# A change to a kernel

A Trainium2 kernel in raw Bass. Each change is traced through the code before it is run; then its result is given, and at the end why.

## The inputs

From the reference program:

~~~python
kernel_name = 'mk_decoder_postln_d2_seqx_r8_b80cb1'
~~~

The reference program's inputs, by name, type and shape:

~~~text
x: float32 [8, 128, 256]
ctx_2048: float32 [8, 128, 256]
L0_attn_qkv_w: float32 [768, 256]
L0_attn_qkv_b: float32 [768]
L0_attn_gate_w: float32 [256, 256]
L0_attn_gate_b: float32 [256]
L0_attn_proj_w: float32 [256, 256]
L0_attn_proj_b: float32 [256]
L0_attn_norm_w: float32 [256]
L0_xattn_ssm_kernel: float32 [16, 256]
L0_xattn_D: float32 [16]
L0_ffn_gate_weight: float32 [8, 256]
L0_ffn_gate_up_weights: float32 [8, 352, 256]
L0_ffn_down_weights: float32 [8, 256, 176]
L0_ffn_shared_gate_up: float32 [704, 256]
L0_ffn_shared_down: float32 [256, 352]
L1_attn_Wq: float32 [256, 2048]
L1_attn_bq: float32 [2048]
L1_attn_Wk: float32 [256, 128]
L1_attn_bk: float32 [128]
L1_attn_Wv: float32 [256, 128]
L1_attn_bv: float32 [128]
L1_attn_Wo: float32 [2048, 256]
L1_attn_bo: float32 [256]
L1_xattn_Wq: float32 [256, 256]
L1_xattn_Wk: float32 [256, 256]
L1_xattn_Wv: float32 [256, 256]
L1_ffn_Wr: float32 [256, 1]
L1_ffn_br: float32 [1]
L1_ffn_W1: float32 [256, 1024]
L1_ffn_b1: float32 [1024]
L1_ffn_W2: float32 [1024, 256]
L1_ffn_b2: float32 [256]
~~~

## The kernel

This version passes the check below. Parts that the changes do not touch are left out, as marked.

~~~python
from contextlib import ExitStack
import numpy as np
import concourse.bass as bass
from concourse import mybir
ALU = mybir.AluOpType
ACT = mybir.ActivationFunctionType
AX = mybir.AxisListType
F32 = mybir.dt.float32
BF16 = mybir.dt.bfloat16
U32 = mybir.dt.uint32
I32 = mybir.dt.int32
P = 128
B, T, C = 8, 128, 256
KC = C // P
PAIRS = B // 2
LN_EPS = 1e-5
RMS_EPS = 1e-6
QMAX = 127.0
TINY = 1e-5
ROUND = 12582912.0
H0, D0 = 16, 16
HS, DS = 16, 8
NE, FE = 8, 176
# ... lines 24 to 27 left out
H2, D2 = 32, 8
DFF = 1024
NFF = DFF // P
# ... lines 31 to 37 stand in the diff
for _name, _width in CONSTS.items():
    CONST_AT[_name] = (_at, _at + _width)
    _at += _width
NCONST = _at
def build(nc, a):
    ctx = ExitStack()
    with ctx:
        def sb(name, shape, dt=F32):
            return ctx.enter_context(nc.sbuf_tensor(name, shape, dt))
        def sem(name):
            return ctx.enter_context(nc.semaphore(name))
# ... lines 49 to 51 left out
        def bank(p, k):
            return PS[:, 4 * p + k, :]
        X = sb("X", [P, B, C])
        const = sb("const", [P, NCONST])
        ident_bf = sb("ident_bf", [P, P], BF16)
# ... lines 57 to 62 left out
        qkv_sign = signs[:, 0:KC * 3 * C // 2].bitcast(BF16).rearrange("p (k n) -> p k n", k=KC)
        proj_sign = signs[:, KC * 3 * C // 2:].bitcast(BF16).rearrange("p (k n) -> p k n", k=KC)
        CT = sb("CT", [P, 2, KC, P])
        proj_b = CT[:, 0, :, :].rearrange("p k t -> p (k t)")
        norm_w = CT[:, 1, :, :].rearrange("p k t -> p (k t)")
# ... lines 68 to 71 left out
        qkv_b = down[:, B * C:B * C + 3 * C]
        big = sb("big", [P, 2 * B * HS * DS * DS])
        Y = big[:, :].rearrange("p (l b n) -> p l b n", l=2, b=B)
# ... lines 75 to 92 left out
        Xc = sb("Xc", [P, 2, C])
        R = sb("R", [P, 2, C])
        XT = sb("XT", [P, 2, KC, P])
        WK = [sb(f"WK{i}", [P, 2, 2048]) for i in range(4)]
        xq = sb("xq", [P, 2, C], BF16)
        xqT = sb("xqT", [P, 2, KC, P], BF16)
        st = sb("st", [P, 2, 6])
# ... lines 100 to 105 stand in the diff
        rec = sb("rec", [P, 2, 64])
        msq = sb("msq", [P, 2, 64])
        rms = sb("rms", [P, 2, 64])
        wsc = sb("wsc", [P, 4])
        d_skip = sb("d_skip", [P, HS])
        lg = sb("lg", [P, 2, NE])
# ... lines 112 to 118 left out
        def cst(name, n=None):
            lo, hi = CONST_AT[name]
            return const[:, lo:hi if n is None else lo + n]
        ident = cst("ident")
        ones = cst("ones")
        const_in = sem("const_in")
        w0_in, w1_in, w2_in, w3_in, w4_in, w5_in = (sem(f"w{i}_in") for i in range(6))
        bf_made = sem("bf_made")
        pads_clear = sem("pads_clear")
        w_abs, w_abs_sum, w_scaled, w_signed = (sem(n) for n in ("w_abs", "w_abs_sum", "w_scaled", "w_signed"))
# ... lines 129 to 140 stand in the diff
            "E": "xT xT_sb qkv sq pad qkT qkT_sb s exp oT oT_sb o",
            "F": "rest logit diag row rank keep ew esum w pick gath gath_sb up gelu down ol pickT pickT_sb back resid stats rstd out",
        }
        S = {f"{stage}_{n}": sem(f"{stage}_{n}") for stage, text in names.items() for n in text.split()}
        def nth(j, p, per=1, k=1, before=0):
            return j * (2 * per) + (p * per + k + before)
        def staggered(eng, turn):
            turn((0, 0), None)
            turn((0, 1), (0, 0))
            with eng.Fori(1, PAIRS) as j:
# ... lines 151 to 156 stand in the diff
             "pick": w[:, 2048:3072].rearrange("p (b n) -> p b n", b=B),
             "pickT": w[:, 3072:4096].rearrange("p (b n) -> p b n", b=B)}
        w = WK[1][:, :, :].rearrange("p a b -> p (a b)")
        F["R"] = w[:, 0:2048].rearrange("p (b n) -> p b n", b=B)
# ... lines 161 to 169 left out
        HEADS_A_TURN = HS // PAIRS
# ... lines 171 to 173 left out
        def head(j, c, before=0):
# ... lines 175 to 180 left out
        def qk_products(eng, p, half):
            qkv = WK[0][:, p, 0:3 * C].rearrange("p (n h d) -> p n h d", n=3, h=H0)
            hs = slice(half * H0 // 2, (half + 1) * H0 // 2)
            return eng.tensor_tensor(WK[1 + half][:, p, :].rearrange("p (h g d) -> p h g d", h=H0 // 2, g=H0),
                                     qkv[:, 0, hs, :].unsqueeze(2).broadcast_to([P, H0 // 2, H0, D0]),
                                     qkv[:, 1, :, :].unsqueeze(1).broadcast_to([P, H0 // 2, H0, D0]), ALU.mult)
        def pv_products(eng, p, half):
            e = probs(p).rearrange("p (h g) -> p h g", h=H0)
            v = WK[0][:, p, 2 * C:3 * C].rearrange("p (g d) -> p d g", g=H0)
            hs = slice(half * H0 // 2, (half + 1) * H0 // 2)
# ... lines 191 to 196 stand in the diff
            return WK[2][:, p, i * 512:(i + 1) * 512]
        late2 = gu_w[:, :, :].rearrange("p k n -> p (k n)")
        def ET(p, i):
# ... lines 200 to 206 left out
        def _(sp):
            sp.dma_start(const[:, :], a["const"]).then_inc(const_in, 16)
            sp.dma_start(ctxT, a["ctxT"]).then_inc(const_in, 16)
            sp.dma_start(d_skip[:, :], rows("d_skip", HS)).then_inc(const_in, 16)
            for dst, src in ((qkv_w, a["qkv_w"]), (proj_w, a["proj_w"]),
                             (qkv_b, rows("qkv_b", 3 * C)), (proj_b, rows("proj_b", C)),
                             (norm_w, rows("norm_w", C))):
                sp.dma_start(dst, src).then_inc(w0_in, 16)
            for p in range(2):
                sp.sem_inc(x_free[p], 1)
            for s in range(5):
                if s == 1:
                    for dst, src in ((gu_w[:, :, :], a["gu_w"]), (w2, a["w2"])):
                        sp.dma_start(dst, src).then_inc(w2_in, 16)
                    sp.wait_ge(S["A_deq"], B)
                    sp.wait_ge(conv_kv, HS)
                    sp.dma_start(down_w, a["down_w"]).then_inc(w2_in, 16)
                if s == 2:
                    sp.wait_ge(S["B_g"], 2 * B)
                    for dst, src in ((wq, a["wq"]), (wkv, a["wkv"]), (wo, a["wo"]), (bq, rows("bq", H1 * D1)),
                                     (bkv, rows("bkv", 2 * D1)), (bo, rows("bo", C))):
                        sp.dma_start(dst, src).then_inc(w3_in, 16)
                    for dst, src in ((xwq, a["xwq"]), (xwkv, a["xwkv"])):
                        sp.dma_start(dst, src).then_inc(w4_in, 16)
                    for dst, src in ((wr, rows("wr", C)), (br, rows("br", 1)), (b1, a["b1"]),
                                     (w1, a["w1"]), (b2, rows("b2", C))):
                        sp.dma_start(dst, src).then_inc(w5_in, 16)
                with sp.Fori(PAIRS * s + 1, PAIRS * (s + 1) + 1) as n:
                    for p in range(2):
                        b = n * 2 + (p - 2 * PAIRS * s - 2)
                        if s:
                            sp.wait_ge(normed, n * 2 + (p - 2 * PAIRS * s - 2 + 1 + B * (s - 1) + 2))
                            src = X[:, b, :]
                        else:
# ... lines 241 to 248 stand in the diff
                        if s == 4:
                            sp.wait_ge(S["E_qkv"], n * 2 + (p - 2 * PAIRS * s - 2 + 1))
                            sp.dma_start(CT[:, p, :, :], a["ctxT"][:, b, :, :]).then_inc(ctx_in[p], 16)
            for b in range(B):
                sp.wait_ge(S["F_out"], b + 1)
                sp.dma_start(a["out"][b, :, :], X[:, b, :]).then_inc(S["F_rest"], 16)
# ... lines 255 to 261 stand in the diff
                pool.drain()
                pool.tensor_tensor(rstd[:, p, :], ve[:, p, :], cst("minus_half", 1), ALU.pow)
                pool.drain()
                pool.tensor_scalar(R[:, p, :], R[:, p, :], mv[:, p, 0:1], rstd[:, p, :], ALU.subtract, ALU.mult)
                pool.drain()
                pool.tensor_copy(X[:, j * 2 + p, :], R[:, p, :]).then_inc(normed, 1)
            pool.wait_ge(const_in, 48)
            def conv_heads(j, cs):
                for c in cs:
# ... lines 271 to 293 stand in the diff
                    pool.wait_ge(S["C_dl"], nth(*new))
                    pool.tensor_tensor(ex[:, p, :], cst("euler"), dl[:, p, :], ALU.pow).then_inc(S["C_ex"], 1)
                if old:
                    norm_tail(*old, 2)
            staggered(pool, turn)
            def rotate_half(j, p):
                q = WK[0][:, p, :].rearrange("p (h t d) -> p h t d", h=H1, t=2)
                o = WK[1][:, p, :].rearrange("p (h t d) -> p h t d", h=H1, t=2)
                sin = cst("sin").rearrange("p (t d) -> p t d", t=2)
                for i in range(4):
                    pool.wait_ge(S["D_qb"], nth(j, p, 4, i + 1))
                    hs = slice(4 * i, 4 * i + 4)
# ... lines 306 to 309 left out
            def divide(j, p):
                e = WK[1][:, p, :].rearrange("p (h k) -> p h k", h=H1)
                for i in range(4):
                    hs = slice(4 * i, 4 * i + 4)
# ... lines 314 to 316 left out
            def turn(new, old):
                if old:
                    divide(*old)
                if new:
                    rotate_half(*new)
                if old:
                    norm_tail(*old, 3)
# ... lines 324 to 328 left out
            pool.tensor_scalar(F["ve"], F["mv"][:, :, 1], LN_EPS, None, ALU.add)
            pool.drain()
            pool.tensor_tensor(F["rstd"], F["ve"], cst("minus_half", B), ALU.pow).then_inc(S["F_rstd"], 1)
        @block.vector
        def _(dve):
            def ln_stats(j, p, s):
                dve.drain()
                dve.bn_stats(st[:, p, :], R[:, p, :])
                dve.drain()
# ... lines 338 to 344 stand in the diff
                dve.drain()
                dve.reciprocal(sm[:, p, 3:4], sm[:, p, scale:scale + 1])
                dve.tensor_scalar(sm[:, p, scale + 1:scale + 2], sm[:, p, scale:scale + 1], wsc[:, wcol:wcol + 1],
                                  1.0 / QMAX, ALU.mult, ALU.mult)
# ... lines 349 to 355 stand in the diff
            dve.tensor_copy(causal_bf[:, :], cst("causal")).then_inc(bf_made, 1)
            dve.wait_ge(w0_in, 80)
            dve.tensor_reduce(wsc[:, 0:1], qkv_w, AX.XY, ALU.add, apply_absolute_value=True)
            dve.tensor_reduce(wsc[:, 1:2], proj_w, AX.XY, ALU.add, apply_absolute_value=True).then_inc(w_abs, 1)
            dve.wait_ge(w_abs_sum, 1)
            dve.tensor_scalar(wsc[:, 2:3], bank(1, 3)[:, 0:1], 1.0 / (3 * C * C), TINY, ALU.mult, ALU.max)
            dve.tensor_scalar(wsc[:, 3:4], bank(1, 3)[:, 1:2], 1.0 / (C * C), TINY, ALU.mult, ALU.max)
            dve.drain()
            def conv_taps(j, cs):
                for c in cs:
# ... lines 366 to 443 stand in the diff
                return bank(p, e % 4)[:, n - 2 * FE:n]
            def route(j, p):
                dve.wait_ge(S["C_gu"], nth(j, p, NU, 1))
# ... lines 447 to 450 left out
                dve.tensor_scalar(dl[:, p, :], lg[:, p, :], top[:, p, 0:1], None, ALU.subtract).then_inc(S["C_dl"], 1)
# ... lines 452 to 460 left out
                dve.tensor_copy(R[:, p, :], Xc[:, p, :]).then_inc(x_free[p], 1)
# ... lines 462 to 478 left out
            def residual(j, p):
                dve.wait_ge(S["C_y"], nth(j, p))
                dve.tensor_tensor(R[:, p, :], bank(p, 0)[:, 0:C], R[:, p, :], ALU.add)
                ln_stats(j, p, 2)
            def turn(new, old):
                if new:
                    route(*new)
                if old:
                    residual(*old)
                if new:
                    activate(*new)
            staggered(dve, turn)
            dve.wait_ge(w3_in, 96)
            def bias(j, p):
# ... lines 493 to 495 left out
                sin = cst("sin")
                dve.wait_ge(S["D_kv"], nth(j, p))
                dve.tensor_tensor(k, bank(p, 0)[:, 0:2 * D1], bkv, ALU.add).then_inc(S["D_kvb"], 1)
# ... lines 499 to 506 left out
                dve.tensor_tensor(R[:, p, :], Xc[:, p, :], bo, ALU.add).then_inc(x_free[p], 1)
                for i in range(4):
                    dve.wait_ge(S["D_q"], nth(j, p, 4, i + 1))
                    dve.tensor_tensor(q[:, i * 512:(i + 1) * 512], bank(p, (i + 1) % 4), bq[:, i * 512:(i + 1) * 512],
                                      ALU.add).then_inc(S["D_qb"], 1)
# ... lines 512 to 519 left out
            def row_max(j, p):
                for i in range(4):
                    hs = slice(4 * i, 4 * i + 4)
# ... lines 523 to 526 left out
            def one_over_sum(j, p):
                for i in range(4):
                    hs = slice(4 * i, 4 * i + 4)
# ... lines 530 to 539 left out
            def residual(j, p):
                dve.wait_ge(S["D_y"], nth(j, p))
                dve.tensor_tensor(R[:, p, :], bank(p, 1)[:, 0:C], R[:, p, :], ALU.add)
                ln_stats(j, p, 3)
            def turn(new, old):
# ... lines 545 to 591 left out
            def residual(j, p):
                dve.wait_ge(S["E_o"], nth(j, p))
                o = PS[:, 4 * p + 2:4 * p + 4, :].rearrange("p k (h d) -> p (k h) d", d=PAD)
                dve.reciprocal(rec[:, p, 0:H2], o[:, :, D2])
                dve.drain()
                att = WK[3][:, p, H2 * PAD:H2 * PAD + C]
                dve.tensor_tensor(att.rearrange("p (h d) -> p h d", d=D2), o[:, :, 0:D2],
                                  rec[:, p, 0:H2].unsqueeze(2).broadcast_to([P, H2, D2]), ALU.mult)
                dve.drain()
                dve.tensor_tensor(R[:, p, :], R[:, p, :], att, ALU.add)
                ln_stats(j, p, 4)
            def turn(new, old):
                if new:
                    normalise_qk(*new)
                if old:
                    residual(*old)
            staggered(dve, turn)
            dve.wait_ge(w5_in, 80)
            for b in range(B):
                dve.wait_ge(normed, 2 + 4 * B + b + 1)
# ... lines 612 to 630 left out
            dve.tensor_tensor(F["e"], F["logit"], F["max"], ALU.subtract).then_inc(S["F_rank"], 1)
# ... lines 632 to 642 left out
            dve.tensor_tensor(F["e"], F["e"], F["keep"], ALU.mult).then_inc(S["F_keep"], 1)
# ... lines 644 to 647 left out
            dve.tensor_scalar(F["R"], X[:, :, :], 2.0, None, ALU.mult)
# ... lines 649 to 652 left out
            dve.tensor_tensor(F["ol"], PS[:, 6, 0:C], b2, ALU.add).then_inc(S["F_ol"], 1)
            for b in range(B):
                dve.wait_ge(S["F_back"], b + 1)
                dve.scalar_tensor_tensor(F["R"][:, b, :], PS[:, b % 4, 0:C], F["w"][:, b:b + 1],
                                         F["R"][:, b, :], ALU.mult, ALU.add)
# ... lines 658 to 660 left out
                dve.bn_aggr(F["mv"][:, b, :], F["st"][:, b, :]).then_inc(S["F_stats"], 1)
            dve.wait_ge(S["F_rstd"], 1)
            for b in range(B):
                dve.tensor_scalar(X[:, b, :], F["R"][:, b, :], F["mv"][:, b, 0:1], F["rstd"][:, b:b + 1],
                                  ALU.subtract, ALU.mult).then_inc(S["F_out"], 1)
        @block.scalar
        def _(act):
# ... lines 668 to 673 stand in the diff
                        act.wait_ge(conv_half if l == 0 else conv_mm, head(j, c, before=2 * l))
                        copy(Y[:, l, :, :].rearrange("p b (h n) -> p b h n", h=HS)[:, :, j * HEADS_A_TURN + c, :],
                             bank(l, 3).rearrange("p (b n) -> p b n", b=B)).then_inc(conv_out, 1)
# ... lines 677 to 694 stand in the diff
            NU = NE + 1
            def silu(j, p, units):
# ... lines 697 to 710 left out
            def turn(new, old):
                if new:
                    xt_copy(*new, "C")
                if old:
                    copy_aT(*old)
                if new:
                    act.wait_ge(S["C_dl"], nth(*new))
                    silu(*new, range(NU))
            staggered(act, turn)
            def copy_kT(j, p):
                act.wait_ge(S["D_qkT"], nth(j, p, 5, 1))
                copy(WK[3][:, p, 512:512 + P], bank(p, 0)[:, 0:P]).then_inc(S["D_qkT_sb"], 1)
            def copy_qT(j, p):
                for i in range(4):
                    act.wait_ge(S["D_qkT"], nth(j, p, 5, i + 2))
                    copy(WK[2][:, p, i * 512:(i + 1) * 512], bank(p, (i + 1) % 4)).then_inc(S["D_qkT_sb"], 1)
# ... lines 727 to 735 left out
            def copy_pT(j, p):
                for i in range(2):
                    act.wait_ge(S["D_pT"], nth(j, p, 4, i + 1))
                    copy(PT3(p, i), bank(p, i + 1)).then_inc(S["D_pT_sa"], 1)
            def copy_o(j, p):
                for i in range(2):
                    act.wait_ge(S["D_o"], nth(j, p, 4, i + 1))
                    copy(WK[0][:, p, i * 512:(i + 1) * 512], bank(p, i + 1)).then_inc(S["D_o_sa"], 1)
            def turn(new, old):
                if new:
                    xt_copy(*new, "D")
                if old:
                    exponentials(*old)
                if old:
                    copy_pT(*old)
                if new:
                    copy_kT(*new)
                if old:
                    copy_o(*old)
                if new:
                    copy_qT(*new)
            staggered(act, turn)
            act.wait_ge(pads_clear, 1)
            def squares(j, p):
                act.wait_ge(S["E_qkv"], nth(j, p, before=2))
# ... lines 761 to 768 left out
            def exponentials(j, p, rd):
                for n in range(4 * rd, 4 * rd + 4):
                    act.wait_ge(S["E_s"], nth(j, p, 8, n + 1))
                    act.activation(WK[1 + n // 4][:, p, (n % 4) * 512:(n % 4 + 1) * 512], bank(p, n % 4), ACT.Exp,
                                   scale=D2 ** -0.5).then_inc(S["E_exp"], 1)
            def copy_oT(j, p):
                for i in range(2):
                    act.wait_ge(S["E_oT"], nth(j, p, 2, i + 1))
                    copy(OT(p)[:, i * 512:(i + 1) * 512], bank(p, i)).then_inc(S["E_oT_sb"], 1)
            def turn(new, old):
                if new:
                    xt_copy(*new, "E")
                if old:
                    exponentials(*old, 0)
                if new:
                    squares(*new)
                if old:
                    exponentials(*old, 1)
                if new:
                    copy_qkT(*new)
                if old:
                    copy_oT(*old)
# ... lines 791 to 798 left out
            for f in range(NFF):
                act.wait_ge(S["F_up"], f + 1)
                act.activation(F["hid"][:, f, :], PS[:, f % 4, 0:P], ACT.Gelu,
                               bias=b1[:, f:f + 1]).then_inc(S["F_gelu"], 1)
        @block.tensor
        def _(pe):
            def turn_x(j, p, s, stage):
                pe.wait_ge(x_in[p], j * 16 + (s * 64 + 16))
                for k in range(KC):
                    last = pe.transpose(bank(p, 0)[:, k * P:(k + 1) * P], Xc[:, p, k * P:(k + 1) * P], ident)
                last.then_inc(S[f"{stage}_xT"], 1)
            pe.sem_inc(conv_mm, 2)
            pe.sem_inc(S["E_qkv"], 2)
# ... lines 812 to 815 left out
            def conv_heads(j, cs):
                for c in cs:
                    near, far = toep[:, c % 2, 0:P], toep[:, c % 2, P:2 * P]
                    pe.wait_ge(conv_w, head(j, c))
                    pe.wait_ge(conv_kv, head(j, c))
                    pe.wait_ge(conv_out, j * (2 * HEADS_A_TURN) + (2 * c + 1))
                    pe.matmul(bank(0, 3), near, conv_kv_tile(c, 0), start=True, stop=True).then_inc(conv_half, 1)
                    pe.wait_ge(conv_out, j * (2 * HEADS_A_TURN) + (2 * c + 2))
# ... lines 824 to 872 stand in the diff
                for e in units:
                    lo = NE + e * 2 * FE if e else 0
                    hi = NE + (e + 1) * 2 * FE
# ... lines 876 to 903 left out
            def turn(new, old):
                if new:
                    pe.wait_ge(stats, nth(new[0] - 1, new[1], before=2 * B))
                    turn_x(*new, 2, "C")
                if old:
                    transpose_act(*old)
                if new:
                    pe.wait_ge(S["C_xT_sb"], nth(*new))
                    gates(*new, (0,))
                if old:
                    project_down(*old)
                if new:
                    gates(*new, range(1, NE))
                    shared_gates(*new)
# ... lines 918 to 924 left out
            def queries(j, p):
                pe.wait_ge(stats, nth(j - 1, p, before=3 * B))
# ... lines 927 to 933 left out
            def transpose_k(j, p):
                pe.wait_ge(S["D_qb"], nth(j, p, 4, 4))
                pe.transpose(bank(p, 0)[:, 0:P], WK[3][:, p, 0:D1], ident).then_inc(S["D_qkT"], 1)
# ... lines 937 to 966 left out
            def project(j, p):
                for i in range(4):
                    pe.wait_ge(S["D_o_sa" if i < 2 else "D_o_sv"], nth(j, p, 2, i % 2 + 1))
                    for h in range(4 * i, 4 * i + 4):
                        last = pe.matmul(bank(p, 1)[:, 0:C], WK[0][:, p, h * T:(h + 1) * T], wo[:, h, :],
                                         start=(h == 0), stop=(h == H1 - 1))
                last.then_inc(S["D_y"], 1)
            def turn(new, old):
# ... lines 975 to 1035 left out
            def turn(new, old):
# ... lines 1037 to 1087 left out
def constants():
    c = np.zeros((P, NCONST), np.float32)
    def put(name, value):
        c[:, CONST_AT[name][0]:CONST_AT[name][1]] = value
# ... lines 1092 to 1096 left out
    put("causal", np.where(t[None, :] <= t[:, None], 0.0, -1e30))
    inv_freq = (1.0 / np.float32(10000.0) ** (np.arange(0, D1, 2, dtype=np.float32) / np.float32(D1))).astype(np.float32)
    ang = (t.astype(np.float32)[:, None] * inv_freq[None, :]).astype(np.float32)
    put("cos", np.tile(np.cos(ang), (1, 2)))
    put("sin", np.concatenate([-np.sin(ang), np.sin(ang)], axis=1))
# ... lines 1102 to 1107 stand in the diff
def kernel(**inputs):
    import concourse.bacc as _bacc
    from concourse.bass_utils import run_bass_kernel_spmd as _run
# ... lines 1111 to 1152 left out
~~~

## The check

Each version is built for the chip and then run in the instruction-level simulator with its race detector on. The run must end, and the outputs must be finite and agree with the reference within bounds. A version can fail by a data race, a semaphore race, a deadlock, NaN or inf, wrong values, a read of memory that it has not written, or a refusal by the build. The simulator fills memory that was never written with NaN and refuses most reads of bytes that still belong to an earlier tile. The race detector takes semaphore waits and drains, with what follows from them, as order. Queue order serves between TensorE's matmuls and transposes, except in the row-tile case below; on another engine it does not order a compute instruction's write after an earlier compute instruction's read, whatever the distance. It also counts as data races, when nothing orders them, two engines on one PSUM bank and 32-partition quadrant, reads included; two matmuls from different row tiles of one tiling mode into one bank and quadrant; and two Pool instructions in which different Q7 cores both read or both write the same 16 partitions, the cores being counted from each operand's start partition. A wait on an engine's compute instruction covers its earlier compute instructions. Most reads of SBUF or PSUM bytes last written under another tensor's name are refused, padding included.

## Change 1, to the kernel above

~~~diff
--- before.py
+++ after.py
@@ -31,7 +31,7 @@
 TOPK = 16
 PAD = 32
 CONSTS = {"ident": 128, "ones": 128, "before": 128, "iota": 128, "causal": 128, "cos": 128,
-          "sin": 128, "minus_half": 64, "rms_eps": 64, "ln_eps": 1,
+          "sin": 128, "minus_half": 64, "rms_eps": 64, "ln_eps": 1, "minus_one": 1,
           "euler": 8, "first_slot": 8}
 CONST_AT = {}
 _at = 0
@@ -100,6 +100,8 @@
         mv = sb("mv", [P, 2, 2])
         ve = sb("ve", [P, 2, 1])
         rstd = sb("rstd", [P, 2, 1])
+        nmean = sb("nmean", [P, 2, 1])
+        shift = sb("shift", [P, 2, 1])
         sm = sb("sm", [P, 2, 16])
         mx = sb("mx", [P, 2, 16])
         nmx = sb("nmx", [P, 2, 16])
@@ -129,12 +131,13 @@
         x_in = [sem(f"x_in{p}") for p in range(2)]
         x_free = [sem(f"x_free{p}") for p in range(2)]
         stats = sem("stats")
+        ln_scale = sem("ln_scale")
         normed = sem("normed")
         ctx_in = [sem(f"ctx_in{p}") for p in range(2)]
         toep_in = [sem(f"toep_in{p}") for p in range(2)]
         conv_w, conv_kv, conv_half, conv_mm, conv_out = (sem(n) for n in ("conv_w", "conv_kv", "conv_half", "conv_mm", "conv_out"))
         names = {
-            "A": "xq xqT xqT_sb qkv deq qk_hi sub exp pv_lo pv_hi att ss rms xq2 xq2T xq2T_sb y",
+            "A": "xq xqT xqT_sb qkv deq qk_hi sub exp pv_lo pv_hi qk att ss rms xq2 xq2T xq2T_sb y",
             "B": "xT g o",
             "C": "xT xT_sb dl ex cw gu silu act aT aT_sb y",
             "D": "xT xT_sb kv kvb q qb rot half qkT qkT_sb s max exp rsum pn pT pT_sa pT_sv o o_sa o_sv y",
@@ -151,6 +154,14 @@
                 turn((j, 0), (j - 1, 1))
                 turn((j, 1), (j, 0))
             turn(None, (PAIRS - 1, 1))
+        def staggered3(eng, turn):
+            turn((0, 0), None, None)
+            turn((0, 1), (0, 0), None)
+            with eng.Fori(1, PAIRS) as j:
+                turn((j, 0), (j - 1, 1), (j - 1, 0))
+                turn((j, 1), (j, 0), (j - 1, 1))
+            turn(None, (PAIRS - 1, 1), (PAIRS - 1, 0))
+            turn(None, None, (PAIRS - 1, 1))
         w = WK[0][:, :, :].rearrange("p a b -> p (a b)")
         F = {"diag": w[:, 0:1024].rearrange("p (b n) -> p b n", b=B),
              "tmp": w[:, 1024:2048].rearrange("p (b n) -> p b n", b=B),
@@ -191,6 +202,8 @@
             return eng.tensor_tensor(WK[1 + half][:, p, :].rearrange("p (h d g) -> p h d g", h=H0 // 2, d=D0),
                                      e[:, hs, :].unsqueeze(2).broadcast_to([P, H0 // 2, D0, H0]),
                                      v.unsqueeze(1).broadcast_to([P, H0 // 2, D0, H0]), ALU.mult)
+        def att_q(p):
+            return WK[3][:, p, 768:768 + C // 2].bitcast(BF16)
         def probs(p):
             return WK[3][:, p, 0:H0 * H0]
         def PT3(p, i):
@@ -241,8 +254,8 @@
                             src = a["x"][b, :, :]
                         sp.wait_ge(x_free[p], n)
                         sp.dma_start(Xc[:, p, :], src).then_inc(x_in[p], 16)
-                        if s == 0 and p == 1:
-                            for c in range(HEADS_A_TURN):
+                        if s == 0:
+                            for c in (2 * p, 2 * p + 1):
                                 h = n * HEADS_A_TURN + (c - HEADS_A_TURN)
                                 sp.wait_ge(conv_mm, n * HEADS_A_TURN + (c + 1 - HEADS_A_TURN))
                                 sp.dma_start(toep[:, c % 2, :], a["toep"][h, :, :]).then_inc(toep_in[c % 2], 16)
@@ -255,7 +268,6 @@
             sp.wait_ge(S["F_rest"], 16 * B)
         @block.gpsimd
         def _(pool):
-            pool.sem_inc(normed, 2)
             def norm_tail(j, p, s):
                 pool.wait_ge(stats, nth(j, p, before=B * s))
                 pool.tensor_tensor(ve[:, p, :], mv[:, p, 1:2], cst("ln_eps"), ALU.add)
@@ -271,23 +283,38 @@
                     pool.wait_ge(conv_mm, head(j, c))
                     conv_products(pool, j, c, 0)
                     conv_products(pool, j, c, 1).then_inc(conv_kv, 1)
-            with pool.Fori(0, PAIRS) as j:
-                conv_heads(j, (0, 1))
-                for p in range(2):
+            def ln_factors(j, p, s):
+                pool.wait_ge(stats, nth(j, p, before=B * s))
+                pool.tensor_tensor(ve[:, p, :], mv[:, p, 1:2], cst("ln_eps"), ALU.add)
+                pool.tensor_tensor(nmean[:, p, :], mv[:, p, 0:1], cst("minus_one"), ALU.mult)
+                pool.drain()
+                pool.tensor_tensor(rstd[:, p, :], ve[:, p, :], cst("minus_half", 1), ALU.pow)
+                pool.drain()
+                pool.tensor_tensor(shift[:, p, :], nmean[:, p, :], rstd[:, p, :], ALU.mult).then_inc(ln_scale, 1)
+            def turn(new, old, older):
+                if new:
+                    j, p = new
+                    conv_heads(j, (2 * p, 2 * p + 1))
+                if old:
+                    j, p = old
+                    pool.wait_ge(S["A_exp"], nth(j, p))
+                    pv_products(pool, p, 1).then_inc(S["A_pv_hi"], 1)
+                if older:
+                    ln_factors(*older, 0)
+                if new:
+                    j, p = new
                     pool.wait_ge(S["A_deq"], nth(j, p))
                     qk_products(pool, p, 1).then_inc(S["A_qk_hi"], 1)
-                conv_heads(j, (2, 3))
-                for p in range(2):
-                    pool.wait_ge(S["A_exp"], nth(j, p))
-                    pv_products(pool, p, 1).then_inc(S["A_pv_hi"], 1)
-                for p in range(2):
+                if old:
+                    j, p = old
                     pool.wait_ge(S["A_ss"], nth(j, p))
                     pool.tensor_tensor(rms[:, p, 0:1], sm[:, p, 4:5], cst("minus_half", 1), ALU.pow).then_inc(S["A_rms"], 1)
-                for p in range(2):
-                    norm_tail(j, p, 0)
-            with pool.Fori(0, PAIRS) as j:
-                for p in range(2):
-                    norm_tail(j, p, 1)
+            staggered3(pool, turn)
+            def turn(new, old):
+                if old:
+                    ln_factors(*old, 1)
+            staggered(pool, turn)
+            pool.wait_ge(normed, 2 + 2 * B)
             def turn(new, old):
                 if new:
                     p = new[1]
@@ -338,7 +365,7 @@
                 dve.bn_aggr(mv[:, p, :], st[:, p, :]).then_inc(stats, 1)
             def r_free(j, p, s):
                 dve.wait_ge(normed, nth(j, p, before=B * s))
-            def quantise(j, p, src, scale, wcol):
+            def quantise(j, p, src, dst, scale, wcol):
                 dve.tensor_reduce(sm[:, p, scale:scale + 1], src, AX.X, ALU.max, apply_absolute_value=True)
                 dve.drain()
                 dve.tensor_scalar(sm[:, p, scale:scale + 1], sm[:, p, scale:scale + 1], TINY, None, ALU.max)
@@ -349,7 +376,7 @@
                 dve.drain()
                 dve.tensor_scalar(XN_q[:, p, :], src, sm[:, p, 3:4], QMAX, ALU.mult, ALU.mult)
                 dve.drain()
-                return dve.tensor_scalar(xq[:, p, :], XN_q[:, p, :], ROUND, -ROUND, ALU.add, ALU.add)
+                return dve.tensor_scalar(dst, XN_q[:, p, :], ROUND, -ROUND, ALU.add, ALU.add)
             XN_q = WK[3][:, :, 1024:1280]
             dve.wait_ge(const_in, 48)
             dve.tensor_copy(ident_bf[:, :], ident)
@@ -366,78 +393,102 @@
                     dve.wait_ge(toep_in[c % 2], j * 32 + (16 * (c // 2) + 16))
                     dve.scalar_tensor_tensor(toep[:, c % 2, 0:P], ident, d_skip[:, bass.ds(j * HEADS_A_TURN + c, 1)],
                                              toep[:, c % 2, 0:P], ALU.mult, ALU.add).then_inc(conv_w, 1)
-            with dve.Fori(0, PAIRS) as j:
-                for p in range(2):
-                    dve.wait_ge(x_in[p], j * 16 + 16)
-                    quantise(j, p, Xc[:, p, :], 0, 2).then_inc(S["A_xq"], 1)
-                for p in range(2):
-                    dve.wait_ge(S["A_qkv"], nth(j, p))
-                    dve.scalar_tensor_tensor(WK[0][:, p, 0:2 * C], bank(p, 1), sm[:, p, 1:2], qkv_b[:, 0:2 * C],
-                                             ALU.mult, ALU.add)
-                    dve.scalar_tensor_tensor(WK[0][:, p, 2 * C:3 * C], bank(p, 2)[:, 0:C], sm[:, p, 1:2],
-                                             qkv_b[:, 2 * C:3 * C], ALU.mult, ALU.add).then_inc(S["A_deq"], 1)
-                conv_taps(j, (0, 1))
-                dve.drain()
-                for p in range(2):
-                    e = probs(p)
-                    qk_products(dve, p, 0)
-                    dve.drain()
-                    for half in range(2):
-                        if half:
-                            dve.wait_ge(S["A_qk_hi"], nth(j, p))
-                        dve.tensor_reduce(e[:, half * 128:half * 128 + 128],
-                                          WK[1 + half][:, p, :].rearrange("p (n d) -> p n d", d=D0), AX.X, ALU.add)
-                    dve.drain()
-                    dve.tensor_reduce(mx[:, p, :], e.rearrange("p (h g) -> p h g", h=H0), AX.X, ALU.max)
-                    dve.drain()
-                    dve.tensor_tensor(e.rearrange("p (h g) -> p h g", h=H0), e.rearrange("p (h g) -> p h g", h=H0),
-                                      mx[:, p, :].unsqueeze(2).broadcast_to([P, H0, H0]), ALU.subtract)\
-                        .then_inc(S["A_sub"], 1)
-                conv_taps(j, (2, 3))
-                for p in range(2):
-                    dve.wait_ge(S["A_exp"], nth(j, p))
-                    pv_products(dve, p, 0).then_inc(S["A_pv_lo"], 1)
-                    dve.tensor_reduce(nmx[:, p, :], probs(p).rearrange("p (h g) -> p h g", h=H0), AX.X, ALU.add)
-                    dve.drain()
-                    dve.reciprocal(rec[:, p, 0:H0], nmx[:, p, :])
-                    dve.drain()
-                for p in range(2):
-                    att = WK[3][:, p, 512:512 + C]
-                    dve.wait_ge(S["A_att"], nth(j, p))
-                    dve.tensor_tensor(att.rearrange("p (h d) -> p h d", d=D0),
-                                      bank(p, 1)[:, 0:C].rearrange("p (h d) -> p h d", d=D0),
-                                      rec[:, p, 0:H0].unsqueeze(2).broadcast_to([P, H0, D0]), ALU.mult)
-                    dve.drain()
-                    dve.tensor_tensor_reduce(XN_q[:, p, :], att, att, 1.0 / C, RMS_EPS, ALU.mult, ALU.add, sm[:, p, 4:5])\
-                        .then_inc(S["A_ss"], 1)
-                for p in range(2):
-                    att = WK[3][:, p, 512:512 + C]
-                    dve.wait_ge(S["A_rms"], nth(j, p))
-                    dve.scalar_tensor_tensor(att, att, rms[:, p, 0:1], norm_w, ALU.mult, ALU.mult)
-                    dve.drain()
-                    quantise(j, p, att, 5, 3).then_inc(S["A_xq2"], 1)
-                for p in range(2):
-                    dve.wait_ge(S["A_y"], nth(j, p))
-                    r_free(j, p, 0)
-                    dve.scalar_tensor_tensor(R[:, p, :], bank(p, 2)[:, 0:C], sm[:, p, 6:7], proj_b, ALU.mult, ALU.add)
-                    dve.drain()
-                    dve.tensor_tensor(R[:, p, :], R[:, p, :], Xc[:, p, :], ALU.add).then_inc(x_free[p], 1)
-                    ln_stats(j, p, 0)
+            def quantise_x(j, p):
+                dve.wait_ge(x_in[p], j * 16 + 16)
+                quantise(j, p, Xc[:, p, :], xq[:, p, :], 0, 2).then_inc(S["A_xq"], 1)
+            def dequantise(j, p):
+                dve.wait_ge(S["A_qkv"], nth(j, p))
+                dve.scalar_tensor_tensor(WK[0][:, p, 0:2 * C], bank(p, 1), sm[:, p, 1:2], qkv_b[:, 0:2 * C],
+                                         ALU.mult, ALU.add)
+                dve.scalar_tensor_tensor(WK[0][:, p, 2 * C:3 * C], bank(p, 2)[:, 0:C], sm[:, p, 1:2],
+                                         qkv_b[:, 2 * C:3 * C], ALU.mult, ALU.add).then_inc(S["A_deq"], 1)
+                dve.drain()
+            def qk_sums(j, p):
+                qk_products(dve, p, 0)
+                dve.drain()
+                dve.tensor_reduce(probs(p)[:, 0:P], WK[1][:, p, :].rearrange("p (n d) -> p n d", d=D0), AX.X, ALU.add)
+            def less_max(j, p):
+                dve.wait_ge(S["A_qk"], nth(j, p))
+                e = probs(p).rearrange("p (h g) -> p h g", h=H0)
+                score = (e[:, 0:H0 // 2, :], bank(p, 2)[:, C:C + P].rearrange("p (h g) -> p h g", g=H0))
+                for half in (1, 0):
+                    dve.tensor_reduce(mx[:, p, half * H0 // 2:(half + 1) * H0 // 2], score[half], AX.X, ALU.max)
+                dve.drain()
+                for half in range(2):
+                    hs = slice(half * H0 // 2, (half + 1) * H0 // 2)
+                    last = dve.tensor_tensor(e[:, hs, :], score[half], mx[:, p, hs].unsqueeze(2).broadcast_to([P, H0 // 2, H0]),
+                                             ALU.subtract)
+                last.then_inc(S["A_sub"], 1)
+            def start_residual(j, p, bias):
+                r_free(j, p, 0)
+                dve.tensor_tensor(R[:, p, :], Xc[:, p, :], bias, ALU.add).then_inc(x_free[p], 1)
+            def weighted_v(j, p):
+                dve.wait_ge(S["A_exp"], nth(j, p))
+                pv_products(dve, p, 0).then_inc(S["A_pv_lo"], 1)
+                dve.tensor_reduce(nmx[:, p, :], probs(p).rearrange("p (h g) -> p h g", h=H0), AX.X, ALU.add)
+                dve.drain()
+                dve.reciprocal(rec[:, p, 0:H0], nmx[:, p, :])
+                dve.drain()
+            def attended(j, p):
+                att = WK[3][:, p, 512:512 + C]
+                dve.wait_ge(S["A_att"], nth(j, p))
+                dve.tensor_tensor(att.rearrange("p (h d) -> p h d", d=D0),
+                                  bank(p, 1)[:, 0:C].rearrange("p (h d) -> p h d", d=D0),
+                                  rec[:, p, 0:H0].unsqueeze(2).broadcast_to([P, H0, D0]), ALU.mult)
+                dve.drain()
+                dve.tensor_tensor_reduce(XN_q[:, p, :], att, att, 1.0 / C, RMS_EPS, ALU.mult, ALU.add, sm[:, p, 4:5])\
+                    .then_inc(S["A_ss"], 1)
+            def quantise_att(j, p):
+                att = WK[3][:, p, 512:512 + C]
+                dve.wait_ge(S["A_rms"], nth(j, p))
+                dve.scalar_tensor_tensor(att, att, rms[:, p, 0:1], norm_w, ALU.mult, ALU.mult)
+                dve.drain()
+                quantise(j, p, att, att_q(p), 5, 3).then_inc(S["A_xq2"], 1)
+            def residual(j, p):
+                dve.wait_ge(S["A_y"], nth(j, p))
+                dve.scalar_tensor_tensor(R[:, p, :], bank(p, 2)[:, 0:C], sm[:, p, 6:7], R[:, p, :], ALU.mult, ALU.add)
+                ln_stats(j, p, 0)
+            def turn(new, old, older):
+                if new:
+                    quantise_x(*new)
+                if older:
+                    residual(*older)
+                if old:
+                    less_max(*old)
+                if new:
+                    conv_taps(new[0], (2 * new[1], 2 * new[1] + 1))
+                if old:
+                    weighted_v(*old)
+                if new:
+                    dequantise(*new)
+                    qk_sums(*new)
+                    start_residual(*new, proj_b)
+                if old:
+                    attended(*old)
+                    quantise_att(*old)
+            staggered3(dve, turn)
             dve.wait_ge(conv_out, 2 + 2 * HS)
-            with dve.Fori(0, PAIRS) as j:
-                for p in range(2):
-                    dve.wait_ge(S["B_xT"], nth(j, p))
-                    for l in range(2):
-                        dve.tensor_tensor(WK[0][:, p, l * 1024:(l + 1) * 1024].rearrange("p (i h j) -> p h i j", i=DS, j=DS),
-                                          Y[:, l, j * 2 + p, :].rearrange("p (h i j) -> p h i j", i=DS, j=DS),
-                                          bank(p, 0)[:, l * P:(l + 1) * P].rearrange("p (h i) -> p h i", i=DS)
-                                          .unsqueeze(3).broadcast_to([P, HS, DS, DS]), ALU.mult)\
-                            .then_inc(S["B_g"], 1)
-                for p in range(2):
-                    dve.wait_ge(S["B_o"], nth(j, p))
-                    r_free(j, p, 1)
-                    dve.tensor_tensor(R[:, p, :], bank(p, 1)[:, 0:C], Xc[:, p, :], ALU.add).then_inc(x_free[p], 1)
-                    ln_stats(j, p, 1)
+            def gate(j, p):
+                dve.wait_ge(S["B_xT"], nth(j, p))
+                for l in range(2):
+                    dve.tensor_tensor(WK[0][:, p, l * 1024:(l + 1) * 1024].rearrange("p (i h j) -> p h i j", i=DS, j=DS),
+                                      Y[:, l, j * 2 + p, :].rearrange("p (h i j) -> p h i j", i=DS, j=DS),
+                                      bank(p, 0)[:, l * P:(l + 1) * P].rearrange("p (h i) -> p h i", i=DS)
+                                      .unsqueeze(3).broadcast_to([P, HS, DS, DS]), ALU.mult)\
+                        .then_inc(S["B_g"], 1)
+                r_free(j, p, 1)
+                dve.tensor_copy(R[:, p, :], Xc[:, p, :]).then_inc(x_free[p], 1)
+                dve.drain()
+            def residual(j, p):
+                dve.wait_ge(S["B_o"], nth(j, p))
+                dve.tensor_tensor(R[:, p, :], bank(p, 1)[:, 0:C], R[:, p, :], ALU.add)
+                ln_stats(j, p, 1)
+            def turn(new, old):
+                if new:
+                    gate(*new)
+                if old:
+                    residual(*old)
+            staggered(dve, turn)
             NU = NE + 1
             def unit(p, e):
                 n = NE + 2 * FE if e == 0 else 2 * FE
@@ -668,6 +719,11 @@
             def copy(dst, src):
                 return act.activation(dst, src, ACT.Copy)
             act.sem_inc(conv_out, 2)
+            act.sem_inc(normed, 2)
+            def normalise(j, p, s):
+                act.wait_ge(ln_scale, nth(j, p, before=B * s))
+                act.activation(X[:, j * 2 + p, :], R[:, p, :], ACT.Identity, bias=shift[:, p, :], scale=rstd[:, p, :])\
+                    .then_inc(normed, 1)
             def conv_copies(j, cs):
                 for c in cs:
                     for l in range(2):
@@ -677,18 +733,29 @@
             act.wait_ge(w0_in, 80)
             act.activation(qkv_sign, qkv_w, ACT.Sign)
             act.activation(proj_sign, proj_w, ACT.Sign).then_inc(w_signed, 1)
-            with act.Fori(0, PAIRS) as j:
-                for p in range(2):
-                    act.wait_ge(S["A_xqT"], nth(j, p))
-                    copy(xqT[:, p, :, :].rearrange("p k t -> p (k t)"), bank(p, 0)[:, 0:P].bitcast(BF16)).then_inc(S["A_xqT_sb"], 1)
-                conv_copies(j, (0, 1))
-                for p in range(2):
+            def copy_xqT(j, p, made, copied):
+                act.wait_ge(made, nth(j, p))
+                copy(xqT[:, p, :, :].rearrange("p k t -> p (k t)"),
+                     bank(p, 0 if made is S["A_xqT"] else 1)[:, 0:P].bitcast(BF16)).then_inc(copied, 1)
+            def turn(new, old, older):
+                if new:
+                    copy_xqT(*new, S["A_xqT"], S["A_xqT_sb"])
+                if old:
+                    j, p = old
                     act.wait_ge(S["A_sub"], nth(j, p))
                     act.activation(probs(p), probs(p), ACT.Exp, scale=D0 ** -0.5).then_inc(S["A_exp"], 1)
-                conv_copies(j, (2, 3))
-                for p in range(2):
-                    act.wait_ge(S["A_xq2T"], nth(j, p))
-                    copy(xqT[:, p, :, :].rearrange("p k t -> p (k t)"), bank(p, 1)[:, 0:P].bitcast(BF16)).then_inc(S["A_xq2T_sb"], 1)
+                if new:
+                    j, p = new
+                    conv_copies(j, (2 * p, 2 * p + 1))
+                if older:
+                    normalise(*older, 0)
+                if old:
+                    copy_xqT(*old, S["A_xq2T"], S["A_xq2T_sb"])
+            staggered3(act, turn)
+            def turn(new, old):
+                if old:
+                    normalise(*old, 1)
+            staggered(act, turn)
             def xt_copy(j, p, stage):
                 act.wait_ge(S[f"{stage}_xT"], nth(j, p))
                 copy(XT[:, p, :, :].rearrange("p k t -> p (k t)"), bank(p, 0)[:, 0:C]).then_inc(S[f"{stage}_xT_sb"], 1)
@@ -824,49 +891,68 @@
                     pe.matmul(bank(1, 3), near, conv_kv_tile(c, 1), start=True, stop=False)
                     pe.matmul(bank(1, 3), far, conv_kv_tile(c, 0), start=False, stop=True).then_inc(conv_mm, 1)
             pe.wait_ge(w_signed, 1)
-            with pe.Fori(0, PAIRS) as j:
-                for p in range(2):
-                    pe.wait_ge(S["A_xq"], nth(j, p))
+            def transpose_xq(j, p, xq_p, k0, made, done):
+                pe.wait_ge(made, nth(j, p))
+                for k in range(KC):
+                    last = pe.transpose(bank(p, k0)[:, 0:P].bitcast(BF16)[:, k * P:(k + 1) * P], xq_p[:, k * P:(k + 1) * P], ident_bf[:, :])
+                last.then_inc(done, 1)
+            def qkv(j, p):
+                pe.wait_ge(S["A_xqT_sb"], nth(j, p))
+                for n, (lo, hi) in enumerate(((0, 512), (512, 768))):
                     for k in range(KC):
-                        last = pe.transpose(bank(p, 0)[:, 0:P].bitcast(BF16)[:, k * P:(k + 1) * P], xq[:, p, k * P:(k + 1) * P], ident_bf[:, :])
-                    last.then_inc(S["A_xqT"], 1)
-                for p in range(2):
-                    pe.wait_ge(S["A_xqT_sb"], nth(j, p))
-                    for n, (lo, hi) in enumerate(((0, 512), (512, 768))):
-                        for k in range(KC):
-                            last = pe.matmul(bank(p, 1 + n)[:, 0:hi - lo], xqT[:, p, k, :], qkv_sign[:, k, lo:hi],
-                                             start=(k == 0), stop=(k == KC - 1))
-                    last.then_inc(S["A_qkv"], 1)
-                conv_heads(j, range(HEADS_A_TURN))
-                for p in range(2):
-                    for half, made in enumerate((S["A_pv_lo"], S["A_pv_hi"])):
-                        pe.wait_ge(made, nth(j, p))
-                        for g in range(H0):
-                            last = pe.matmul(bank(p, 1)[:, half * P:(half + 1) * P], ident,
-                                             WK[1 + half][:, p, :].rearrange("p (n g) -> p g n", g=H0)[:, g, :],
-                                             start=(g == 0), stop=(g == H0 - 1))
-                    last.then_inc(S["A_att"], 1)
-                for p in range(2):
-                    pe.wait_ge(S["A_xq2"], nth(j, p))
-                    for k in range(KC):
-                        last = pe.transpose(bank(p, 1)[:, 0:P].bitcast(BF16)[:, k * P:(k + 1) * P], xq[:, p, k * P:(k + 1) * P], ident_bf[:, :])
-                    last.then_inc(S["A_xq2T"], 1)
-                for p in range(2):
-                    pe.wait_ge(S["A_xq2T_sb"], nth(j, p))
-                    for k in range(KC):
-                        last = pe.matmul(bank(p, 2)[:, 0:C], xqT[:, p, k, :], proj_sign[:, k, :], start=(k == 0), stop=(k == KC - 1))
-                    last.then_inc(S["A_y"], 1)
-            with pe.Fori(0, PAIRS) as j:
-                for p in range(2):
-                    turn_x(j, p, 1, "B")
-                for p in range(2):
-                    for l in range(2):
-                        pe.wait_ge(S["B_g"], nth(j, p, 2, l + 1))
-                        for i in range(DS):
-                            c = l * 1024 + i * P
-                            last = pe.matmul(bank(p, 1)[:, l * P:(l + 1) * P], WK[0][:, p, c:c + P], ident,
-                                             start=(i == 0), stop=(i == DS - 1))
-                    last.then_inc(S["B_o"], 1)
+                        last = pe.matmul(bank(p, 1 + n)[:, 0:hi - lo], xqT[:, p, k, :], qkv_sign[:, k, lo:hi],
+                                         start=(k == 0), stop=(k == KC - 1))
+                last.then_inc(S["A_qkv"], 1)
+            def pv_sums(j, p):
+                for half, made in enumerate((S["A_pv_lo"], S["A_pv_hi"])):
+                    pe.wait_ge(made, nth(j, p))
+                    for g in range(H0):
+                        last = pe.matmul(bank(p, 1)[:, half * P:(half + 1) * P], ident,
+                                         WK[1 + half][:, p, :].rearrange("p (n g) -> p g n", g=H0)[:, g, :],
+                                         start=(g == 0), stop=(g == H0 - 1))
+                last.then_inc(S["A_att"], 1)
+            def qk_sums(j, p):
+                pe.wait_ge(S["A_qk_hi"], nth(j, p))
+                for d in range(D0):
+                    last = pe.matmul(bank(p, 2)[:, C:C + P], ident,
+                                     WK[2][:, p, :].rearrange("p (n d) -> p d n", d=D0)[:, d, :],
+                                     start=(d == 0), stop=(d == D0 - 1))
+                last.then_inc(S["A_qk"], 1)
+            def project(j, p):
+                pe.wait_ge(S["A_xq2T_sb"], nth(j, p))
+                for k in range(KC):
+                    last = pe.matmul(bank(p, 2)[:, 0:C], xqT[:, p, k, :], proj_sign[:, k, :], start=(k == 0), stop=(k == KC - 1))
+                last.then_inc(S["A_y"], 1)
+            def turn(new, old, older):
+                if new:
+                    transpose_xq(*new, xq[:, new[1], :], 0, S["A_xq"], S["A_xqT"])
+                if older:
+                    pe.wait_ge(stats, nth(*older))
+                if new:
+                    qkv(*new)
+                    conv_heads(new[0], (2 * new[1], 2 * new[1] + 1))
+                if old:
+                    pv_sums(*old)
+                if new:
+                    qk_sums(*new)
+                if old:
+                    transpose_xq(*old, att_q(old[1]), 1, S["A_xq2"], S["A_xq2T"])
+                    project(*old)
+            staggered3(pe, turn)
+            def gated_sums(j, p):
+                for l in range(2):
+                    pe.wait_ge(S["B_g"], nth(j, p, 2, l + 1))
+                    for i in range(DS):
+                        c = l * 1024 + i * P
+                        last = pe.matmul(bank(p, 1)[:, l * P:(l + 1) * P], WK[0][:, p, c:c + P], ident,
+                                         start=(i == 0), stop=(i == DS - 1))
+                last.then_inc(S["B_o"], 1)
+            def turn(new, old):
+                if new:
+                    turn_x(*new, 1, "B")
+                if old:
+                    gated_sums(*old)
+            staggered(pe, turn)
             NU = NE + 1
             pe.wait_ge(w2_in, 48)
             def gates(j, p, units):
@@ -1102,6 +1188,7 @@
     put("minus_half", -0.5)
     put("rms_eps", RMS_EPS)
     put("ln_eps", LN_EPS)
+    put("minus_one", -1.0)
     put("euler", np.e)
     put("first_slot", TOPK * np.arange(B)[None, :])
     return c
~~~

### Trace

1. The hunks in order.
 - CONSTS gains `minus_one` (one fp32 column). New tensors are `nmean` and `shift`, [P,2,1]. New semaphores are `ln_scale` and `A_qk`.
 - `staggered3` gives each turn new n, old n-1, older n-2; new and older share parity p. `att_q(p)` is WK[3] columns 768:896 as 256 bf16.
 - SP loads toep heads 2p, 2p+1 after each x load.
 - Pool's initial `normed` increment moves to Act. Pool makes LayerNorm factors for stages A and B, and waits `normed` 18 before stage C.
 - DVE: stage A becomes a three-deep pipeline, stage B two-deep; R is seeded early, and upper-half scores come from PSUM.
 - Act: `normalise` writes X; exp, conv copies and xqT copies are reordered.
 - PE: `qk_sums` goes into bank(p,2) columns 256:384, and the rest is reordered.

2. Constants and operands. `put("minus_one", -1.0)` fills the column and the const DMA brings it in under `const`; Pool waits `const_in` 48. `nmean` and `shift` are written by Pool before any read. The Identity activation takes [P,1] scale and bias, which the Trainium skill's ScalarE page allows: func(scale·in + bias). The result rstd·R − mean·rstd is the old formula. Growth is a few dozen bytes.

3. Does the toep schedule stall? `conv_mm` starts at 2. For n=1, p=0, heads 0 and 1 need 1 and 2, met at once. For p=1, heads 2 and 3 need 3 and 4, met by heads 0 and 1 of turn 0. For n=2, p=0, x needs `x_free[0]` ≥ 2, given by `start_residual(0,0)` in turn 0; head 4 needs 5, met by head 2 in turn 1. Last trip: head 15 needs 16, met by head 13 in turn (3,0). No stall.

4. Is there a cycle in a middle turn n?
 - DVE: xq(n); residual(n-2) on A_y; less_max(n-1) on A_qk; taps(n); weighted_v(n-1) on A_exp; dequantise(n) on A_qkv; start_residual(n) on normed; attended(n-1) on A_att; quantise_att on A_rms.
 - PE: xq transpose; stats(n-2); qkv(n) on A_xqT_sb; conv; pv_sums(n-1); qk_sums(n) on A_qk_hi; xq2 transpose; project.
 - Act: xqT copy; exp(n-1); conv copies; normalise(n-2); xq2T copy.
 - Pool: conv products; pv high(n-1) on A_exp; factors(n-2) on stats; qk high(n) on A_deq; rms(n-1) on A_ss.
 A_y(n-2) and A_qk(n-1) come from PE's turn n-1. `start_residual(n)` needs normalise(n-2), hence conv copies(n) and factors(n-2); those need DVE taps and residual, both earlier in DVE's turn. PE's pv_sums precedes qk_sums, and needs only DVE weighted_v and Pool's second item. No cycle. The flush turns drop the new items: stats(6) comes from residual(6), A_y(7) from project(7), then residual(7) releases PE's last wait.

5. PSUM between n and n-2, same parity. `qkv(n)` overwrites bank(p,1), last read by Act's xq2T copy, for which `project(n-2)` waited. It overwrites bank(p,2), last read by residual(n-2); `pe.wait_ge(stats, nth(*older))` stands before it. Bank(p,0) is freed by PE's earlier `A_xqT_sb` wait.

6. Can `qk_sums` meet DVE's dequantise in bank(p,2)? PE waits A_qk_hi(n), and Pool produced that only after A_deq(n), which sits on the second dequantise instruction, the bank's last reader. Its start flag clears bits across the bank, as the skill's PSUM page says, but not data; the qkv group is closed. `project` later starts its own group at columns 0:256, after A_xq2, which follows less_max's read of the scores.

7. WK[2]: Pool writes products(n), PE reads them, Pool writes pv products in turn n+1. Is PE finished? Pool waits A_exp(n), which follows A_sub(n), which follows DVE's wait on A_qk(n). The next qk products, at n+2, follow Pool's A_ss(n), after A_att. Layout (8 heads × 16 g, 16 d) gives 128 columns in h,g order, matching `score[1]`.

8. WK[1], probs and WK[0]. `pv_products` overwrites WK[1] after DVE's reduce read it; `quantise_x` of the next turn drains between, even in turn (0,1). PE's read of WK[1] is covered by A_att before `qk_sums(n+2)`. `less_max` reads probs[0:128] a turn after the reduce, with the same drains, and drains before its in-place subtraction. WK[0] at n+2: DVE's pv read is followed by drains, Pool's by A_att.

9. WK[3]: probs 0:256, att 512:768, att_q 768:896, XN_q 1024:1280, disjoint. Rewriting att_q two turns later follows residual's wait on A_y, after PE's transpose. xqT serves both copies: A_xq2T covers PE's qkv read, and A_xqT(n+2) comes after project(n). The place of `conv_kv_tile` is among left-out lines; no printed line puts it on 768:896.

10. sm and R. quantise_x(n) runs before residual(n-2) with the same p. Does it destroy the scale? It writes columns 0, 1, 3; residual reads 6. Column 6 is next written in turn n+1. R is seeded after `r_free`; with initial 2, index n requires normalise(n-2), R's last reader.

11. LayerNorm scalars. Pool rewrites rstd, shift and nmean for n after stats(n), which follows DVE's normed wait for n-2, so Act's read is finished. mv is rewritten by DVE only after that same wait, which follows Pool's reads through `ln_scale`. Two drains order Pool's three levels.

12. `normed` now has two incrementing engines. Is an increment unordered? Act gives 2+16 = 18; `pool.wait_ge(normed, 2 + 2 * B)` is 18, before Pool's first stage-C increment. The same wait covers the shared rstd and R.

13. Stage B. gate(n) writes WK[0][p] after residual(n-2) waited B_o(n-2), so PE's read is done. turn_x(n) overwrites bank(p,0) after PE waited B_g(n-2). gated_sums(n) overwrites bank(p,1) after B_g(n), which follows residual(n-2) on DVE. Xc is freed after B_xT, covering PE's read. First gate: normed ≥ 9 means normalise(6) done, R[0]'s last reader. SP's s=1 DMAs into down still wait A_deq and conv_kv, covering every dequantise and conv product. Stage C opens on stats 15 and 16, after the final bank reads.

14. Weighing: no fault is found. The riskiest new access is PE's `qk_sums` into bank(p,2) columns 256:384 beside DVE's reads of that bank; `pool.wait_ge(S["A_deq"], nth(j, p))` followed by PE's A_qk_hi wait closes it. Rounding shifts from summing in PE are fp32-sized. What remains is the unseen placement of conv buffers. The forecast is a pass.

Verdict before the run: it passes the check (chance of passing: 87 in 100).

### Result

The version passed the check.

## Why change 1 passed

A near version failed with a data race:

~~~text
RaceCondition: Single-core race (core 0)
READ(R) without proper synchronization with prior op WRITE(R) which is DVE instruction #273, but this READ is only synchronized with DVE instructions through #272.
Prior Instruction I-1112 : DVE TensorCopy wait:S[normed]>=9 out=[dt.float32@R_set:[[512, 128], [1, 256]]] in=[dt.float32@Xc_set:[[512, 128], [1, 256]]]  update:S[x_free0]++1
Current Instruction I-1119 : DVE TensorTensor wait:S[B_o]>=1 out=[dt.float32@R_set:[[512, 128], [1, 256]]] in=[dt.float32@PS_set+512:[[4096, 128], [1, 256]], dt.float32@R_set:[[512, 128], [1, 256]]] op=AluOpType.add 
~~~

From that version to this one (the hunks that bear on the fault; 6 others are left out):

~~~diff
--- before.py
+++ after.py
@@ -476,4 +479,5 @@
                 r_free(j, p, 1)
                 dve.tensor_copy(R[:, p, :], Xc[:, p, :]).then_inc(x_free[p], 1)
+                dve.drain()
             def residual(j, p):
                 dve.wait_ge(S["B_o"], nth(j, p))
~~~

The easiest break is stage B's seed of `R`. `gate` now writes it with `dve.tensor_copy(R[:, p, :], Xc[:, p, :])`, and `residual` later reads it back in `bank(p, 1)[:, 0:C], R[:, p, :], ALU.add`.

In the near version I-1112 is the copy of `gate(0, 0)`: its wait `normed>=9` is `r_free` with 0 + 1 + 8. I-1119 is the add of `residual(0, 0)`, waiting `B_o>=1`. That wait reaches back through PE's `gated_sums` to `B_g` at 2, raised by the multiply just before the copy. It therefore covers DVE through #272 and leaves out the copy, #273. The copy's own increment, `x_free[p]`, is not waited on by DVE.

The `dve.drain()` after the copy is the line that differs, and it orders the write before the read. The drain in `gate(0, 1)` also stands before `residual(0, 0)`; from `residual(0, 1)` on, the flush turn included, the drains of `ln_stats` in the residual before it stand between as well.

The deciding rule is stated with the check: semaphore waits and drains, with what follows from them, are order, and DVE queue order is not. The Trainium skill's VectorE page agrees that the pipeline flush does not make a same-engine read-after-write safe.

Stage A's seed has drains too: `attended` or the next `quantise_x` runs one before `residual`.

On a chip. No chip run of this version is shown, and a pass in the simulator leaves that open.

The trace in hindsight. The forecast was right. Steps 4 to 8 and 13 closed the cycle, the PSUM reuse and the buffer reuse.

Step 10 ordered the seed of `R` only after Act's last read, and step 13 never named the drain in `gate`. The write-then-read of `R` on DVE, the near version's fault, went untested.

False or loose steps:
- Step 2, "a few dozen bytes", is loose rather than false: the new elements alone are 4 + 8 + 8 = 20 bytes per partition, before any alignment.
- Step 8, "`quantise_x` of the next turn drains between": the first flush turn has no `quantise_x`; drains in `attended(3, 0)` and `residual(3, 0)` serve there.

Step 9 rested on the left-out `conv_kv_tile`; the pass settles that doubt for the simulator.

To carry over. When a DVE operation is split into an early seed and a later add to it, check that a drain, or a wait reaching the seed itself, stands between them. A wait on a product of the instructions before the seed does not cover the seed.
